# A change to a kernel

A Trainium2 kernel in raw Bass. Each change is traced through the code before it is run; then its result is given, and at the end why.

## The kernel

This version passes the check below. Parts that the changes do not touch are left out, as marked.

~~~python
from contextlib import ExitStack
import numpy as np
import concourse.bass as bass
from concourse import mybir
ALU = mybir.AluOpType
ACT = mybir.ActivationFunctionType
F32 = mybir.dt.float32
F32R = mybir.dt.float32r
BF16 = mybir.dt.bfloat16
I32 = mybir.dt.int32
AX_X = mybir.AxisListType.X
P = 128
BANK = 512
SLAB = 256
# ... lines 15 to 18 left out
        self.nc, self.at, self.end = nc, start, end
    def tile(self, name, shape, dtype=F32):
        size = {F32: 4, F32R: 4, I32: 4, BF16: 2}[dtype]
        for n in shape[1:]:
            size *= n
        t = self.nc.alloc_sbuf_tensor_at(name, list(shape), dtype, offset=self.at)
        self.at += (size + 31) // 32 * 32
        assert self.at <= self.end, (name, self.at, self.end)
        return t
# ... lines 28 to 32 left out
):
    TOK, DM = x.shape
    DI = conv_b.shape[0]
    NS = A_log.shape[1]
    R = W_dt.shape[0]
    HD = Wq.shape[1]
    DH = P
    NH = HD // DH
    INTER = gate_idx_T.shape[1]
    NLUT = lut.shape[0]
    NT = TOK // P
    KD = DM // P
    CT = DI // P
# ... lines 46 to 51 left out
    MW = [min(P, INTER - m * P) for m in range(FM)]
    with ExitStack() as ctx:
        sem = lambda name: ctx.enter_context(nc.semaphore(name))
        psum = ctx.enter_context(nc.psum_tensor("psum", [P, 8, BANK], F32))
        base = (nc.sbuf_base + 31) // 32 * 32
        top = nc.sbuf_usable_end // 32 * 32
        keep = SbufPlan(nc, base, top)
        ident = keep.tile("ident", [P, P])
# ... lines 60 to 72 left out
        convb_half = keep.tile("convb_half", [P, CT])
        bdt = keep.tile("bdt", [P, CT])
        dskip = keep.tile("dskip", [P, CT])
        alog = keep.tile("alog", [P, CT, NS])
        aneg = keep.tile("aneg", [P, CT, NS])
        carry = keep.tile("carry", [P, CT, NS])
        bq_t = keep.tile("bq_t", [P, NH])
# ... lines 80 to 87 stand in the diff
        xnT_at = keep.at
        xnT = keep.pair("xnT", [P, KD, TOK])
        def cursor(at, end=top):
            return SbufPlan(nc, at, end)
        mp = cursor(keep.at)
        wx = mp.pair("wx", [P, CT, R + 2 * NS])
        wdt = mp.pair("wdt", [P, DI])
        wout = mp.pair("wout", [P, CT, DM])
        xc = mp.tile("xc", [P, CT, TOK])
        inner_hi_t = mp.tile("inner_hi", [P, CT, TOK], F32R)
        raws = mp.at
        inner = (inner_hi_t, mp.tile("inner_lo", [P, CT, TOK], F32R))
        rp = cursor(raws, mp.at)
        wx_raw = rp.tile("wx_raw", [P, CT, R + 2 * NS])
        wdt_raw = rp.tile("wdt_raw", [P, DI])
        wout_raw = rp.tile("wout_raw", [P, CT, DM])
        building = mp.at
        dtu = mp.tile("dtu", [P, CT, TOK])
        rings_at = mp.at
        mp.at += 9 * 4 * TOK
# ... lines 108 to 118 stand in the diff
        pre = cursor(shared)
        win_raw = pre.tile("win_raw", [P, KD, 2 * DI])
        win = pre.pair("win", [P, KD, 2 * DI])
        taps = [pre.tile(f"taps{i}", [P, TOK]) for i in range(2)]
        tanh_xz = [pre.tile(f"tanh_xz{i}", [P, TOK]) for i in range(2)]
        sz2 = cursor(shared).tile("sz2", [P, CT, TOK])
        assert pre.at <= top - 4 * P
        dtin = cursor(xn_at).pair("dtin", [P, 1, TOK])
        softp = taps
        HALF = TOK // 2
# ... lines 129 to 171 left out
        qstage = [qstage0, cursor(late).tile("qstage1", [P, HH, NH, HTOK])]
        pT.append(cursor(top - 2 * 4 * NT * SLAB).pair("pT1", [P, NT, SLAB]))
        q_raw = [xn[:, i * NT // 2:(i + 1) * NT // 2].rearrange("p t c -> p (t c)").rearrange(
            "p (c t) -> p c t", c=NH) for i in range(2)]
        wgu_dram = [nc.dram_tensor(f"wgu_dram{i}", [P, KD, 2 * INTER], F32, kind="Internal").ap() for i in range(2)]
        wdn_dram = [nc.dram_tensor(f"wdn_dram{i}", [P, FM, DM], F32, kind="Internal").ap() for i in range(2)]
# ... lines 178 to 184 stand in the diff
        carried = sem("carried")
        q_start_stored, q_half_stored, q_end_stored = (
            sem(n) for n in ("q_start_stored", "q_half_stored", "q_end_stored"))
# ... lines 188 to 193 stand in the diff
        dve_own = sem("dve_own")
        act_own = sem("act_own")
        pool_own = sem("pool_own")
        ln_stats, ln_mv, ln_rstd, ln_xn, ln_turned, ln_hi, ln_lo = (
# ... lines 198 to 205 stand in the diff
         weighed, y_added, y_read, inner_f, inner_hi, inner_a_lo, inner_b_lo, op_made, res1) = (
            sem(n) for n in (
                "xz_made", "tap_mid", "conv_done", "tanh_done", "gated", "xc_hi", "xc_lo", "xd_made", "xd_hi",
                "xd_lo", "dtp_made", "softp_done", "relu_done", "dt_done", "dtu_done", "decay_done", "drive_done", "scanned", "weighed", "y_added", "y_read", "inner_f", "inner_hi",
                "inner_a_lo", "inner_b_lo", "op_made", "res1"))
        gu_made, f_tanhed, f_gated, f_mult, hid_hi, hid_lo, dn_made, f_res = (
            sem(n) for n in ("gu_made", "f_tanhed", "f_gated", "f_mult", "hid_hi", "hid_lo", "dn_made", "f_res"))
        (wq_split, w_split, q_hi, q_split, unit_made, unit_hi, unit_done, scored, max_done, exp_done, inv_done,
         normed, turned, pT_hi, pT_lo, pv_made, oT_hi, oT_lo, bo_added) = (
            sem(n) for n in (
# ... lines 216 to 218 left out
        x_t = x.rearrange("(t p) c -> p t c", p=P)
        out_t = out.rearrange("(t p) c -> p t c", p=P)
        f32 = lambda t: t.bitcast(F32)
        def product(e, acc, pairs, first=True, last=True):
            n = len(pairs)
            for i, ((wh, wl), (mh, ml)) in enumerate(pairs):
                e.matmul(acc, wh, mh, start=first and i == 0, stop=False)
                e.matmul(acc, wh, ml, start=False, stop=False)
                mm = e.matmul(acc, wl, mh, start=False, stop=last and i == n - 1)
            return mm
# ... lines 229 to 232 left out
        def split_lo(e, lo, src, hi):
            return e.tensor_tensor(lo, src, f32(hi), ALU.subtract)
        builds = []
        for kt in range(KD):
            for g, src in enumerate((gate_idx_T, up_idx_T)):
                for c in range(0, INTER, BW):
                    builds.append((wgu_dram, (slice(None), kt, slice(g * INTER + c, g * INTER + c + BW)),
                                   src[kt * P:(kt + 1) * P, c:c + BW], P, BW))
# ... lines 241 to 250 stand in the diff
            s, c = divmod(j, CT)
            return s % NS not in (0, NS - 1) and (c == CT - 1 or (c == 1 and s % 2 == 1))
        pool_upto_step = [sum(map(pool_weighs, range(j + 1))) for j in range(STEPS)]
# ... lines 254 to 273 left out
        def all_spilled(e):
            for i in range(3):
                e.wait_ge(spilled[i], 32 * ((NBUILD + 2 - i) // 3))
# ... lines 277 to 362 left out
        def load_w(e, n):
# ... lines 364 to 366 left out
            cols = slice(r * 2 * DH, (r + 1) * 2 * DH)
            src = Wo[cols, :] if name == "wo" else (Wk if name == "wk" else Wv)[:, cols]
            e.dma_start(w_raw[:], src.rearrange("(k p) n -> p k n", p=P)).then_inc(ld["w"], 16)
        def load_rows(e, s):
# ... lines 371 to 375 left out
            src = bc_dram.rearrange("(w n) t -> w n t", w=2)[:, n, half * HALF:(half + 1) * HALF]
            e.dma_start(rows[s % 3][:], src.rearrange("(o w) t -> o w t", o=1).broadcast_to(
# ... lines 378 to 421 stand in the diff
            load_wq(e, 0)
            load_w(e, 0)
# ... lines 424 to 442 left out
            for i in range(NT):
                e.wait_ge(f_res, NT + i + 1)
                e.dma_start(out_t[:, i], res[:, i]).then_inc(out_stored, 16)
            e.wait_ge(out_stored, 16 * NT)
        def turn_normed(e, L, g):
            e.wait_ge(ln_xn, NT * L + 2 * g + 2)
            if g >= 2 or (L, g) == (1, 1):
                e.wait_ge(ln_lo, 4 * L + (g if g < 2 else g - 1))
            for t in range(2):
                for k in range(KD):
# ... lines 453 to 461 stand in the diff
                if 3 <= m < 3 + CT:
                    e.wait_ge(conv_done, m - 2)
                if m >= 3 + CT:
                    e.wait_ge(gated, m - 2)
                for n in range(NB):
                    if m == 0:
                        e.wait_ge(ln_lo, 2 * n + 2)
                    mm = product(e, psum[:, slot(m) + n], [
# ... lines 470 to 502 stand in the diff
            for j in sum_order:
                s, c = divmod(j, CT)
# ... lines 505 to 508 left out
                e.matmul(psum[:, c], ident[:], src, start=s % NS == 0,
# ... lines 510 to 518 left out
        def way_out(e, i):
# ... lines 520 to 531 left out
            mm = product(e, psum[:, way_bank(i), 0:DM], [
# ... lines 533 to 539 left out
        def pe_ffn(e, f):
            Q = 2 * FM
            def gate_up(k):
# ... lines 543 to 547 left out
                for g in range(2):
                    mm = product(e, psum[0:MW[m], f_slot(k) + g], [
# ... lines 550 to 685 left out
        def _(e):
# ... lines 687 to 704 left out
        def act_mamba(e):
            slot = lambda n: 2 * (n % 3)
            two = lambda n: psum[:, slot(n):slot(n) + 2].rearrange("p a b -> p (a b)")
            def tap(m):
                e.wait_ge(xz_made, m + 1)
                if m >= 2:
                    e.wait_ge(gated, m - 1)
                nc.scalar.activation(taps[m % 2][:], two(m), ACT.Identity, bias=convb_half[:, m:m + 1],
                                     scale=convw_half[:, m, 1:2]).then_inc(tap_mid, 1)
            def tanh(m):
                if m >= 2:
                    e.wait_ge(gated, m - 1)
                if m < CT:
                    e.wait_ge(conv_done, m + 1)
                    nc.scalar.activation(tanh_xz[m % 2][:], taps[m % 2][:], ACT.Tanh).then_inc(tanh_done, 1)
                else:
                    e.wait_ge(xz_made, m + 1)
                    nc.scalar.activation(tanh_xz[m % 2][:], two(m), ACT.Tanh, scale=0.5).then_inc(tanh_done, 1)
            def xc_high(m):
                e.wait_ge(gated, m + 1)
                nc.scalar.activation(inner[0][:, m], xc[:, m], ACT.Copy).then_inc(xc_hi, 1)
            def x_dbl_high(m):
                e.wait_ge(xd_made, m + 1)
# ... lines 728 to 734 stand in the diff
                    e.wait_ge(gated, 2 * CT)
                e.wait_ge(dtp_made, c + 1)
# ... lines 737 to 767 stand in the diff
                s, c = divmod(j, CT)
                half = s // NS
                if j >= 2:
                    e.wait_ge(scanned, j - 1)
                nc.scalar.activation(decay[j % 2], dt[:, c, half * HALF:(half + 1) * HALF], ACT.Exp,
                                     scale=aneg[:, c, s % NS:s % NS + 1]).then_inc(decay_done, 1)
            def carry_state(j):
                s, c = divmod(j, CT)
                e.wait_ge(scanned, j + 1)
                nc.scalar.activation(carry[:, c, s:s + 1], state[j % 4][:, HALF - 1:HALF],
# ... lines 778 to 784 stand in the diff
                    e.wait_ge(weighed, dve_upto_step[CT * s - 1])
                nc.scalar.activation(c_psum, c_row[s % 3], ACT.Copy).then_inc(c_ready, 1)
# ... lines 787 to 802 left out
                inner_high(e, c, 1)
        def inner_high(e, c, half):
# ... lines 805 to 831 stand in the diff
                n, m = divmod(k, FM)
                w = MW[m]
# ... lines 834 to 836 left out
                nc.scalar.activation(f_tanh[k % 2][0:w], psum[0:w, f_slot(k)], ACT.Tanh,
                                     scale=0.5).then_inc(f_tanhed, 1)
# ... lines 839 to 847 left out
        def hid_high(e, f, k):
            n, m = divmod(k, FM)
            e.wait_ge(f_mult, 2 * FM * f + k + 1)
            nc.scalar.activation(hid[n][0][0:MW[m], m], f_prod[k % 2][0:MW[m]], ACT.Copy,
                                 scale=0.5).then_inc(hid_hi, 1)
# ... lines 853 to 857 left out
        def act_attention(e):
            def unit(u):
# ... lines 860 to 865 left out
                if kind == "K":
                    nc.scalar.activation(unit_target(u, 0), acc, ACT.Identity,
                                         bias=bk_t[:, a:a + 1]).then_inc(unit_hi, 1)
# ... lines 869 to 888 left out
            def value_hi(n):
# ... lines 890 to 892 left out
                nc.scalar.activation(dst[0], src, ACT.Identity,
                                     bias=bv_t[:, n // NT:n // NT + 1]).then_inc(oT_hi, 1)
# ... lines 895 to 917 left out
        def turned_views(n, t, a, b):
            c = (n % 2) * P
            dst = [p[:, a:b, c:c + P] for p in pT[n // 2 % 2]]
            src = psum[:, 4 + t % 2, 0:(b - a) * P].rearrange("p (j c) -> p j c", c=P)
            return dst, src
        def value_views(s):
            h, g = divmod(s, NT // 2)
            dst = [t[:, h % 2, g * SLAB:(g + 1) * SLAB] for t in oT[h // 2 % 2]]
# ... lines 926 to 931 stand in the diff
            act_layer_norm(e, 0)
            e.wait_ge(ld["wx"], 16)
            nc.scalar.activation(wx[0][:], wx_raw[:], ACT.Copy).then_inc(mw_hi, 1)
            e.wait_ge(ld["wdt"], 16)
            nc.scalar.activation(wdt[0][:], wdt_raw[:], ACT.Copy).then_inc(mw_hi, 1)
            e.wait_ge(ld["wout"], 16)
            nc.scalar.activation(wout[0][:], wout_raw[:], ACT.Copy).then_inc(mw_hi, 1)
# ... lines 939 to 956 left out
        def dve_layer_norm(e, L, ready, residual=lambda i: None):
            for g in range(NT // 2 + 2):
                if g < NT // 2:
                    residual(2 * g)
                    residual(2 * g + 1)
                    ln_statistics(e, L, g, ready)
                if 1 <= g <= NT // 2:
                    ln_normalise(e, L, g - 1)
                if g >= 2:
                    turned_low(e, L, g - 2)
        def turned_low(e, L, g):
# ... lines 968 to 999 stand in the diff
            def conv(m):
                t = taps[m % 2]
                e.wait_ge(tap_mid, m + 1)
                nc.vector.scalar_tensor_tensor(out=t[:, 1:TOK], in0=two(m)[:, 0:TOK - 1], scalar=convw_half[:, m, 0:1],
                                               in1=t[:, 1:TOK], op0=ALU.mult, op1=ALU.add).then_inc(dve_own, 1)
                own[0] += 1
                e.wait_ge(dve_own, own[0])
                nc.vector.scalar_tensor_tensor(out=t[:, 0:TOK - 1], in0=two(m)[:, 1:TOK], scalar=convw_half[:, m, 2:3],
                                               in1=t[:, 0:TOK - 1], op0=ALU.mult, op1=ALU.add).then_inc(conv_done, 1)
            def gate(m):
                e.wait_ge(tanh_done, m + 1)
                if m >= CT + 2:
                    e.wait_ge(xz_made, 2 * CT)
                src = taps[m % 2][:] if m < CT else two(m)
                dst = xc[:, m] if m < CT else sz2[:, m - CT]
                nc.vector.scalar_tensor_tensor(out=dst, in0=tanh_xz[m % 2][:], scalar=1.0, in1=src,
                                               op0=ALU.add, op1=ALU.mult).then_inc(gated, 1)
            def x_dbl_low():
                e.wait_ge(xd_hi, 1)
                nc.vector.tensor_tensor(dtin[1][:, 0, 0:TOK], two(2 * CT), f32(dtin[0][:, 0, 0:TOK]),
                                        ALU.subtract).then_inc(xd_lo, 1)
# ... lines 1021 to 1048 stand in the diff
                s, c = divmod(j, CT)
                e.wait_ge(decay_done, j + 1)
                e.wait_ge(drive_done, j + 1)
# ... lines 1052 to 1068 left out
            def dt_times_x(c, half):
                cols = slice(half * HALF, (half + 1) * HALF)
                e.wait_ge(dt_done, c + 1)
                nc.vector.tensor_tensor(dtu[:, c, cols], dt[:, c, cols], xc[:, c, cols], ALU.mult).then_inc(dtu_done, 1)
            def skip(c, half):
                cols = slice(half * HALF, (half + 1) * HALF)
# ... lines 1075 to 1077 left out
                nc.vector.scalar_tensor_tensor(out=dtu[:, c, cols], in0=xc[:, c, cols], scalar=dskip[:, c:c + 1],
                                               in1=psum[:, c], op0=ALU.mult, op1=ALU.add).then_inc(y_read, 1)
            def silu_gate(c, half):
                cols = slice(half * HALF, (half + 1) * HALF)
# ... lines 1082 to 1088 stand in the diff
            for j in range(steps + 1):
                s, c = divmod(j, CT)
                if j < steps:
                    scan(j)
# ... lines 1093 to 1119 left out
        own = [0]
# ... lines 1121 to 1178 left out
        def dve_attention(e):
# ... lines 1180 to 1235 left out
            for n in range(NH * NT):
# ... lines 1237 to 1245 left out
                if n < NT:
                    nc.vector.tensor_tensor(res[:, n], res[:, n], bo_row[:], ALU.add).then_inc(bo_added, 1)
            value_lo(NH * NT - 1)
            dve_layer_norm(e, 3, lambda i: (unit_done, unit_no[("O", NP - 1, i // 2)] + 1),
                           lambda i: None if i % 2 else unit(("O", NP - 1, i // 2)))
# ... lines 1251 to 1263 stand in the diff
            nc.vector.tensor_scalar(convb_half[:], convb[:], 0.5, None, ALU.mult).then_inc(small_done, 1)
            e.wait_ge(consts_made, 3)
            nc.vector.tensor_copy(ident_r[:], ident[:]).then_inc(consts_cast, 1)
            nc.vector.tensor_copy(ident_b[:], ident[:]).then_inc(consts_cast, 1)
# ... lines 1268 to 1272 left out
        def pool_rstd(e, L, g):
            two = slice(2 * g, 2 * g + 2)
# ... lines 1275 to 1285 left out
        def pool_lo(e, lo, src, hi, s):
            split_lo(nc.gpsimd, lo, src, hi).then_inc(s, 1)
        def pool_attention(e):
# ... lines 1289 to 1307 left out
            def q_piece(h, pc):
# ... lines 1309 to 1317 left out
                hi, lo = (t[:, pc * SLAB:(pc + 1) * SLAB].rearrange("p (t c) -> p t c", c=NH) for t in q[h % 2])
# ... lines 1319 to 1352 left out
                    split("wo", r, st - 12)
        @block.gpsimd
        def _(e):
            nc.gpsimd.memset(ident[:], 0.0).then_inc(pool_own, 1)
            nc.gpsimd.memset(causal[:], 0.0).then_inc(pool_own, 1)
            nc.gpsimd.memset(half_neg[:], -0.5).then_inc(consts_made, 1)
            e.wait_ge(pool_own, 2)
            pown[0] += 2
            nc.gpsimd.affine_select(out=ident[:], in_=ident[:], compare_op=ALU.not_equal, fill=1.0, base=0,
                                    pattern=[[-1, P]], channel_multiplier=1).then_inc(consts_made, 1)
# ... lines 1363 to 1400 stand in the diff
                pool_lo(e, inner[1][:, c, cols], dtu[:, c, cols], inner[0][:, c, cols], inner_a_lo)
            def pool_weigh(j):
# ... lines 1403 to 1407 left out
                nc.gpsimd.tensor_tensor(pool_weighted[n % 2], state[j % 4], c_row[j // CT % 3],
                                        ALU.mult).then_inc(pool_weighed, 1)
# ... lines 1410 to 1459 left out
~~~

## The check

Each version is built for the chip and then run in the instruction-level simulator with its race detector on. The run must end, and the outputs must be finite and agree with the reference within bounds. A version can fail by a data race, a semaphore race, a deadlock, NaN or inf, wrong values, a read of memory that it has not written, or a refusal by the build. The simulator fills memory that was never written with NaN and refuses most reads of bytes that still belong to an earlier tile.

## Change 1, to the kernel above

~~~diff
--- before.py
+++ after.py
@@ -80,8 +80,6 @@
         bk_t = keep.tile("bk_t", [P, NH])
         bv_t = keep.tile("bv_t", [P, NH])
         bo_row = keep.tile("bo_row", [P, DM])
-        lut_row = keep.tile("lut_row", [P, NLUT])
-        lut_step = keep.tile("lut_step", [P, NLUT // 2])
         res = keep.tile("res", [P, NT, DM])
         xn_at = keep.at
         xn = keep.tile("xn", [P, NT, DM])
@@ -108,11 +106,18 @@
         rings_end = mp.at
         bp = cursor(building, mp.at)
         BW = INTER // 2
-        idx_t = [bp.tile(f"idx{i}", [P, BW], I32) for i in range(2)]
-        bits = [[bp.tile(f"bit{k}_{i}", [P, BW], I32) for k in range(4)] for i in range(2)]
-        picked = [bp.tile(f"picked{i}", [P, BW]) for i in range(3)]
-        picks = [[bp.tile(f"pick{k}_{i}", [P, BW]) for k in range(1, NLUT // 2)] for i in range(2)]
-        pick = lambda b: [picked[b % 3]] + picks[b % 2]
+        KG, RG = 4, 32
+        KK = NLUT // KG
+        idx_t = [bp.tile(f"idx{i}", [P, KG * BW], I32) for i in range(2)]
+        idx_b = [bp.tile(f"idx_b{i}", [P, KG * BW], BF16) for i in range(2)]
+        masks = [[bp.tile(f"mask{k}_{i}", [P, KG * BW], BF16) for k in range(KK)] for i in range(2)]
+        lut_sel = bp.tile("lut_sel", [P, KK])
+        lut_rest = [bp.tile(f"lut_rest{i}", [P, KK]) for i in range(2)]
+        limbs = bp.tile("limbs", [P, 3, KK], BF16)
+        group = bp.tile("group", [P, 1])
+        same_row = bp.tile("same_row", [P, RG])
+        lutw = bp.tile("lutw", [P, 3 * KK, RG], BF16)
+        bp = cursor(mp.at - 3 * 2 * 4 * BW, mp.at)
         built = [bp.pair(f"built{i}", [P, BW]) for i in range(3)]
         bc = mp.tile("bc", [2 * NS, TOK])
         shared = mp.at
@@ -178,7 +183,7 @@
         bc_dram = nc.dram_tensor("bc_dram", [2 * NS, TOK], F32, kind="Internal").ap()
         q_dram = nc.dram_tensor("q_dram", [NH, P, NH * HTOK], F32, kind="Internal").ap()
         ld = {n: sem("ld_" + n) for n in (
-            "x", "win", "small", "scan", "lut", "bias", "wx", "wdt", "wout", "idx0", "idx1",
+            "x0", "x1", "x2", "x3", "win", "small", "scan", "lut", "bias", "wx", "wdt", "wout", "idx0", "idx1",
             "wgu", "wdn", "w", "wq0", "wq1", "q0", "q1", "rows0", "rows1", "rows2")}
         bc_copied, bc_stored, c_ready, pool_weighed = (
             sem(n) for n in ("bc_copied", "bc_stored", "c_ready", "pool_weighed"))
@@ -188,6 +193,7 @@
         wq_hi = sem("wq_hi")
         consts_made = sem("consts_made")
         ones_made = sem("ones_made")
+        group_made = sem("group_made")
         consts_cast = sem("consts_cast")
         out_stored = sem("out_stored")
         spilled = [sem(f"spilled{i}") for i in range(3)]
@@ -198,8 +204,9 @@
             sem(n) for n in ("ln_stats", "ln_mv", "ln_rstd", "ln_xn", "ln_turned", "ln_hi", "ln_lo"))
         win_hi, win_x_lo, win_z_lo = sem("win_hi"), sem("win_x_lo"), sem("win_z_lo")
         mw_hi, mw_lo = sem("mw_hi"), sem("mw_lo")
-        bits_done, act_picks, pool_picks, weight_picked, weight_hi, weight_lo = (
-            sem(n) for n in ("bits_done", "act_picks", "pool_picks", "weight_picked", "weight_hi", "weight_lo"))
+        lut_made, act_cast, pool_cast, masks_made, weight_made, weight_hi, weight_lo = (
+            sem(n) for n in ("lut_made", "act_cast", "pool_cast", "masks_made", "weight_made", "weight_hi",
+                             "weight_lo"))
         small_done = sem("small_done")
         (xz_made, tap_mid, conv_done, tanh_done, gated, xc_hi, xc_lo, xd_made, xd_hi, xd_lo, dtp_made,
          softp_done, relu_done, dt_done, dtu_done, decay_done, drive_done, scanned,
@@ -241,10 +248,21 @@
         for m in range(FM):
             builds.append((wdn_dram, (slice(0, MW[m]), m, slice(None)), down_idx_T[m * P:m * P + MW[m], :], MW[m], DM))
         NBUILD = len(builds)
-        PICKS = NLUT // 2
-        act_share = [4 if build[3:] == (P, BW) else 2 for build in builds]
-        act_upto = lambda b: sum(act_share[:b + 1])
-        pool_upto = lambda b: PICKS * (b + 1) - act_upto(b)
+        row_groups = lambda b: (builds[b][3] + RG - 1) // RG
+        idx_loads = lambda b: KG * (1 if builds[b][3] % RG == 0 else 2)
+        idx_upto = lambda b: 16 * sum(idx_loads(a) for a in range(b % 2, b + 1, 2))
+        def wide(t, b):
+            return t[:, 0:row_groups(b) * builds[b][4]]
+        def wait_cast(e, b):
+            if b % 2:
+                e.wait_ge(pool_cast, b // 2 + 1)
+            else:
+                e.wait_ge(act_cast, b // 2 + 1)
+        def wait_cast_inputs(e, b):
+            e.wait_ge(ld[f"idx{b % 2}"], idx_upto(b))
+            if b >= 2:
+                e.wait_ge(masks_made, KK * (b - 1))
+        dt_slot = lambda c: 2 * CT + 1 + c + c // 2
         STEPS = 2 * CT * NS
         LAG = 3
         def pool_weighs(j):
@@ -378,44 +396,58 @@
                 [P, 2, HALF])).then_inc(ld[f"rows{s % 3}"], 16)
         def load_indices(e, b):
             _, _, src, parts, cols = builds[b]
-            e.dma_start(idx_t[b % 2][0:parts, 0:cols], src).then_inc(ld[f"idx{b % 2}"], 16)
+            if b >= 2:
+                wait_cast(e, b - 2)
+            whole = parts // RG
+            for k in range(KG):
+                at = slice(k * RG, (k + 1) * RG)
+                e.dma_start(idx_t[b % 2][at, 0:whole * cols].rearrange("r (j c) -> r j c", c=cols),
+                            src[0:whole * RG].rearrange("(j r) c -> r j c", r=RG)).then_inc(ld[f"idx{b % 2}"], 16)
+                if parts > whole * RG:
+                    e.dma_start(idx_t[b % 2][k * RG:k * RG + parts - whole * RG, whole * cols:(whole + 1) * cols],
+                                src[whole * RG:parts]).then_inc(ld[f"idx{b % 2}"], 16)
+        def spill(e, b):
+            dram, where, _, parts, cols = builds[b]
+            e.wait_ge(weight_lo, b + 1)
+            for i, t in enumerate(built[b % 3]):
+                e.dma_start(dram[i][where], f32(t[0:parts, 0:cols])).then_inc(spilled[b % 3], 16)
         @block.sync
         def _(e):
-            e.dma_start(res[:], x_t).then_inc(ld["x"], 16)
+            for g in range(NT // 2):
+                e.dma_start(res[:, 2 * g:2 * g + 2], x_t[:, 2 * g:2 * g + 2]).then_inc(ld[f"x{g}"], 16)
             e.dma_start(win_raw[:], W_in.rearrange("(k p) n -> p k n", p=P)).then_inc(ld["win"], 16)
+            load_indices(e, 0)
+            load_indices(e, 1)
             with nc.allow_non_contiguous_dma(reason="small vectors"):
-                e.dma_start(lut_row[:], lut.rearrange("(o n) -> o n", o=1).broadcast_to([P, NLUT])).then_inc(ld["lut"], 16)
-                load_indices(e, 0)
                 e.dma_start(convw[:], conv_w.rearrange("(c p) o k -> p c (o k)", p=P)).then_inc(ld["small"], 16)
                 e.dma_start(convb[:], conv_b.rearrange("(c p) -> p c", p=P)).then_inc(ld["small"], 16)
-                load_indices(e, 1)
                 e.dma_start(wx_raw[:], W_x.rearrange("(c p) n -> p c n", p=P)).then_inc(ld["wx"], 16)
                 e.dma_start(wdt_raw[:], W_dt).then_inc(ld["wdt"], 16)
                 e.dma_start(wout_raw[:], W_out.rearrange("(c p) n -> p c n", p=P)).then_inc(ld["wout"], 16)
+                load_indices(e, 2)
+                load_indices(e, 3)
                 for t, v in ((bdt, b_dt), (dskip, D)):
                     e.dma_start(t[:], v.rearrange("(c p) -> p c", p=P)).then_inc(ld["scan"], 16)
                 e.dma_start(alog[:], A_log.rearrange("(c p) s -> p c s", p=P)).then_inc(ld["scan"], 16)
-                for t, v in ((bq_t, bq), (bk_t, bk), (bv_t, bv)):
-                    e.dma_start(t[:], v.rearrange("(c p) -> p c", p=P)).then_inc(ld["bias"], 16)
-                e.dma_start(bo_row[:], bo.rearrange("(o n) -> o n", o=1).broadcast_to([P, DM])).then_inc(ld["bias"], 16)
-            for b in range(2, NBUILD + 3):
+            for b in range(4, NBUILD + 3):
                 if b < NBUILD:
-                    e.wait_ge(bits_done, 4 * (b - 1))
                     load_indices(e, b)
-                if b >= 3:
-                    dram, where, _, parts, cols = builds[b - 3]
-                    e.wait_ge(weight_lo, b - 2)
-                    for i, t in enumerate(built[b % 3]):
-                        e.dma_start(dram[i][where], f32(t[0:parts, 0:cols])).then_inc(spilled[b % 3], 16)
-                if b == 2 * CT + 4:
+                spill(e, b - 4)
+                if b == 2 * CT + 3:
                     e.wait_ge(bc_copied, 1)
                     e.dma_start(bc_dram, bc[:]).then_inc(bc_stored, 16)
-            all_spilled(e)
+            spill(e, NBUILD - 1)
+            e.wait_ge(weight_made, NBUILD)
             e.wait_ge(bc_stored, 16)
             for s in range(3):
                 load_rows(e, s)
             e.wait_ge(dt_done, CT)
+            all_spilled(e)
             load_ffn_weights(e, 0)
+            with nc.allow_non_contiguous_dma(reason="small vectors"):
+                for t, v in ((bq_t, bq), (bk_t, bk), (bv_t, bv)):
+                    e.dma_start(t[:], v.rearrange("(c p) -> p c", p=P)).then_inc(ld["bias"], 16)
+                e.dma_start(bo_row[:], bo.rearrange("(o n) -> o n", o=1).broadcast_to([P, DM])).then_inc(ld["bias"], 16)
             for s in range(3, 2 * NS):
                 load_rows(e, s)
             e.wait_ge(op_made, NT)
@@ -453,9 +485,25 @@
                     mm = e.transpose(psum[:, turn_bank(L, g), (2 * t + k) * P:(2 * t + k + 1) * P],
                                      xn[:, 2 * g + t, k * P:(k + 1) * P], ident[:])
             mm.then_inc(ln_turned, 1)
+        def made_weight(e, b):
+            _, _, _, parts, cols = builds[b]
+            e.wait_ge(masks_made, KK * (b + 1))
+            if b == 0:
+                e.wait_ge(lut_made, 1)
+            if b >= 2:
+                e.wait_ge(weight_lo, b - 1)
+            else:
+                e.wait_ge(ln_lo, 3 + b)
+            for k in range(KK):
+                for l in range(3):
+                    for j in range(row_groups(b)):
+                        mm = e.matmul(psum[j * RG:(j + 1) * RG, 6 + b % 2, 0:cols], lutw[:, l * KK + k],
+                                      masks[b % 2][k][:, j * cols:(j + 1) * cols],
+                                      start=k == 0 and l == 0, stop=k == KK - 1 and l == 2)
+            mm.then_inc(weight_made, 1)
         def pe_mamba(e):
             slot = lambda n: 2 * (n % 3)
-            for m in range(2 * CT):
+            def xz(m):
                 if m in (0, CT):
                     e.wait_ge(win_hi, 1 + m // CT)
                     e.wait_ge(win_z_lo if m else win_x_lo, 1)
@@ -470,33 +518,61 @@
                         (cut(win, slice(None), k, slice(m * P, (m + 1) * P)),
                          cut(xnT, slice(None), k, slice(n * BANK, (n + 1) * BANK))) for k in range(KD)])
                 mm.then_inc(xz_made, 1)
-            e.wait_ge(mw_hi, 2)
-            e.wait_ge(mw_lo, 2)
-            for m, (a, b) in enumerate(((0, R), (R, R + 2 * NS))):
+            def x_dbl(m):
+                a, b, at = ((0, R, 2 * CT), (R, R + 2 * NS, 2 * CT + 3))[m]
                 if m == 0:
+                    e.wait_ge(mw_hi, 2)
+                    e.wait_ge(mw_lo, 2)
                     e.wait_ge(gated, 2 * CT - 2)
                     e.wait_ge(xc_lo, CT)
                 else:
-                    e.wait_ge(gated, 2 * CT - 1)
+                    e.wait_ge(xd_lo, 1)
                 for n in range(NB):
-                    mm = product(e, psum[0:b - a, slot(2 * CT + m) + n], [
+                    mm = product(e, psum[0:b - a, slot(at) + n], [
                         (cut(wx, slice(None), c, slice(a, b)),
                          cut(inner, slice(None), c, slice(n * BANK, (n + 1) * BANK))) for c in range(CT)])
                 mm.then_inc(xd_made, 1)
-            for c in range(CT):
-                e.wait_ge(xd_lo, 1)
+            def dt_raw(c):
                 if c == 0:
+                    e.wait_ge(xd_lo, 1)
+                    e.wait_ge(gated, 2 * CT - 1)
+                elif c == 1:
                     e.wait_ge(gated, 2 * CT)
-                elif c == 2:
-                    e.wait_ge(bc_copied, 1)
-                elif c == 3:
-                    e.wait_ge(relu_done, 1)
-                    e.wait_ge(softp_done, 1)
+                else:
+                    e.wait_ge(relu_done, c - 1)
+                    e.wait_ge(softp_done, c - 1)
                 for n in range(NB):
-                    mm = product(e, psum[:, slot(2 * CT + 2 + c) + n], [
+                    mm = product(e, psum[:, slot(dt_slot(c)) + n], [
                         (cut(wdt, slice(None), slice(c * P, (c + 1) * P)),
                          dtin_cut(n))])
                 mm.then_inc(dtp_made, 1)
+            made = lambda b: made_weight(e, b)
+            xz(0)
+            xz(1)
+            made(0)
+            xz(2)
+            made(1)
+            xz(3)
+            xz(4)
+            xz(5)
+            made(2)
+            xz(6)
+            made(3)
+            xz(7)
+            x_dbl(0)
+            made(4)
+            made(5)
+            dt_raw(0)
+            dt_raw(1)
+            made(6)
+            x_dbl(1)
+            made(7)
+            made(8)
+            dt_raw(2)
+            made(9)
+            dt_raw(3)
+            for b in range(10, NBUILD):
+                made(b)
             e.wait_ge(consts_cast, 2)
             e.wait_ge(relu_done, CT)
             e.wait_ge(softp_done, CT)
@@ -728,7 +804,7 @@
                 if m == 0:
                     nc.scalar.activation(dtin[0][:, 0, 0:TOK], two(2 * CT), ACT.Copy).then_inc(xd_hi, 1)
                 else:
-                    nc.scalar.activation(bc[:], two(2 * CT + 1)[0:2 * NS], ACT.Copy).then_inc(bc_copied, 1)
+                    nc.scalar.activation(bc[:], two(2 * CT + 3)[0:2 * NS], ACT.Copy).then_inc(bc_copied, 1)
             def softplus_part(c):
                 if c == 0:
                     e.wait_ge(ld["scan"], 48)
@@ -737,31 +813,65 @@
                 if c >= 2:
                     e.wait_ge(dt_done, c - 1)
                 t = softp[c % 2]
-                nc.scalar.activation(t[:], two(2 * CT + 2 + c), ACT.Abs, bias=bdt[:, c:c + 1]).then_inc(act_own, 1)
+                nc.scalar.activation(t[:], two(dt_slot(c)), ACT.Abs, bias=bdt[:, c:c + 1]).then_inc(act_own, 1)
                 e.wait_ge(act_own, 2 * c + 1)
                 nc.scalar.activation(t[:], t[:], ACT.Exp, scale=-1.0).then_inc(act_own, 1)
                 e.wait_ge(act_own, 2 * c + 2)
                 nc.scalar.activation(t[:], t[:], ACT.Ln, bias=ones_col[:]).then_inc(softp_done, 1)
-            e.wait_ge(small_done, 2)
+            def cast(b):
+                wait_cast_inputs(e, b)
+                nc.scalar.activation(wide(idx_b[b % 2], b), wide(idx_t[b % 2], b), ACT.Copy).then_inc(act_cast, 1)
+            def high(b):
+                _, _, _, parts, cols = builds[b]
+                e.wait_ge(weight_made, b + 1)
+                if b >= 3:
+                    e.wait_ge(spilled[b % 3], 32 * (b // 3))
+                nc.scalar.activation(built[b % 3][0][0:parts, 0:cols], psum[0:parts, 6 + b % 2, 0:cols],
+                                     ACT.Copy).then_inc(weight_hi, 1)
+            e.wait_ge(small_done, 1)
             e.wait_ge(ones_made, 1)
-            for b in range(NBUILD):
-                act_build(e, b)
-                if b < CT:
-                    tap(b)
-                if 1 <= b < CT + 1:
-                    tanh(b - 1)
-                if 2 <= b < CT + 2:
-                    xc_high(b - 2)
-                for m in {CT + 1: (4,), CT + 2: (5,), CT + 3: (6, 7)}.get(b, ()):
-                    tanh(m)
-                if b == 2 * CT:
-                    x_dbl_high(0)
-                if b == 2 * CT + 1:
-                    x_dbl_high(1)
-                    nc.scalar.preload_act_table_set("natural_log_exp_and_others")
-                if NBUILD - CT - 1 <= b < NBUILD - 1:
-                    softplus_part(b - NBUILD + CT + 1)
-            weight_high(e, NBUILD - 1)
+            cast(0)
+            tap(0)
+            tap(1)
+            tanh(0)
+            cast(2)
+            tap(2)
+            tanh(1)
+            xc_high(0)
+            tap(3)
+            tanh(2)
+            high(0)
+            xc_high(1)
+            tanh(3)
+            high(1)
+            xc_high(2)
+            tanh(4)
+            xc_high(3)
+            tanh(5)
+            cast(4)
+            high(2)
+            tanh(6)
+            high(3)
+            tanh(7)
+            cast(6)
+            x_dbl_high(0)
+            nc.scalar.preload_act_table_set("natural_log_exp_and_others")
+            high(4)
+            cast(8)
+            high(5)
+            softplus_part(0)
+            high(6)
+            x_dbl_high(1)
+            softplus_part(1)
+            high(7)
+            cast(10)
+            high(8)
+            softplus_part(2)
+            high(9)
+            cast(12)
+            softplus_part(3)
+            for b in range(10, NBUILD):
+                high(b)
             e.wait_ge(ld["scan"], 48)
             nc.scalar.activation(aneg[:], alog[:], ACT.Exp).then_inc(act_own, 1)
             def decay_of(j):
@@ -778,7 +888,8 @@
                                      ACT.Copy).then_inc(carried, 1)
             e.wait_ge(relu_done, CT)
             e.wait_ge(dt_done, CT)
-            e.wait_ge(small_done, 3)
+            e.wait_ge(small_done, 2)
+            e.wait_ge(weight_lo, NBUILD)
             def c_copy(s):
                 wait_rows(e, s)
                 if s:
@@ -805,27 +916,6 @@
             e.wait_ge(inner_f, CT * half + c + 1)
             cols = slice(half * HALF, (half + 1) * HALF)
             nc.scalar.activation(inner[0][:, c, cols], dtu[:, c, cols], ACT.Copy).then_inc(inner_hi, 1)
-        def act_build(e, b):
-            _, _, _, parts, cols = builds[b]
-            a = lambda t: t[0:parts, 0:cols]
-            e.wait_ge(bits_done, 4 * b + 1)
-            if b >= 2:
-                e.wait_ge(weight_picked, 7 * (b - 1))
-            if b >= 3:
-                e.wait_ge(weight_lo, b - 2)
-            for k in range(act_share[b]):
-                nc.scalar.activation(a(pick(b)[k]), a(bits[b % 2][0]), ACT.Identity,
-                                     bias=lut_row[0:parts, 2 * k:2 * k + 1],
-                                     scale=lut_step[0:parts, k:k + 1]).then_inc(act_picks, 1)
-            if b >= 1:
-                weight_high(e, b - 1)
-        def weight_high(e, b):
-            _, _, _, parts, cols = builds[b]
-            e.wait_ge(weight_picked, 7 * (b + 1))
-            if b >= 3:
-                e.wait_ge(spilled[b % 3], 32 * (b // 3))
-            nc.scalar.activation(built[b % 3][0][0:parts, 0:cols], picked[b % 3][0:parts, 0:cols],
-                                 ACT.Copy).then_inc(weight_hi, 1)
         def act_ffn(e, f):
             Q = 2 * FM
             for k in range(Q):
@@ -926,6 +1016,10 @@
             return dst, psum[:, job_bank(s), 0:SLAB]
         @block.scalar
         def _(e):
+            with nc.allow_non_contiguous_dma(reason="small vectors"):
+                table = lut.rearrange("(o n k) -> o n k", o=1, k=KG)
+                for k in range(KG):
+                    e.dma_start(lut_sel[k * RG:(k + 1) * RG], table[:, :, k].broadcast_to([RG, KK])).then_inc(ld["lut"], 16)
             e.wait_ge(ld["win"], 16)
             for cols in (slice(0, DI), slice(DI, 2 * DI)):
                 nc.scalar.activation(win[0][:, :, cols], win_raw[:, :, cols], ACT.Copy).then_inc(win_hi, 1)
@@ -968,32 +1062,38 @@
             e.wait_ge(ln_hi, 4 * L + g + 1)
             src, dst = turn_views(L, g)
             nc.vector.tensor_tensor(dst[1], src, f32(dst[0]), ALU.subtract).then_inc(ln_lo, 1)
-        def dve_bits(e, b):
-            dram, where, src, parts, cols = builds[b]
-            a = lambda t: t[0:parts, 0:cols]
-            e.wait_ge(ld[f"idx{b % 2}"], 16 * (b // 2 + 1))
+        def dve_masks(e, b):
+            wait_cast(e, b)
             if b >= 2:
-                e.wait_ge(weight_picked, 7 * (b - 1))
-                e.wait_ge(act_picks, act_upto(b - 2))
-                e.wait_ge(pool_picks, pool_upto(b - 2))
-            for k, t in enumerate(bits[b % 2]):
-                nc.vector.tensor_single_scalar(a(t), a(idx_t[b % 2]), 1 << k, ALU.bitwise_and).then_inc(bits_done, 1)
-        def dve_build(e, b):
-            if b + 1 < NBUILD:
-                dve_bits(e, b + 1)
-            dram, where, src, parts, cols = builds[b]
-            a = lambda t: t[0:parts, 0:cols]
-            pk, bt = pick(b), bits[b % 2]
-            e.wait_ge(act_picks, act_upto(b))
-            e.wait_ge(pool_picks, pool_upto(b))
-            e.wait_ge(bits_done, 4 * (b + 1))
-            n = 0
-            for level, step in ((1, 1), (2, 2), (3, 4)):
-                if n:
-                    e.wait_ge(weight_picked, 7 * b + n)
-                for k in range(0, PICKS, 2 * step):
-                    nc.vector.copy_predicated(a(pk[k]), a(bt[level]), a(pk[k + step])).then_inc(weight_picked, 1)
-                    n += 1
+                e.wait_ge(weight_made, b - 1)
+            for k in range(KK):
+                nc.vector.tensor_scalar(wide(masks[b % 2][k], b), wide(idx_b[b % 2], b), float(KG * k), group[:, 0:1],
+                                        ALU.subtract, ALU.is_equal).then_inc(masks_made, 1)
+        def dve_weight_low(e, b):
+            _, _, _, parts, cols = builds[b]
+            hi, lo = (t[0:parts, 0:cols] for t in built[b % 3])
+            e.wait_ge(weight_hi, b + 1)
+            nc.vector.tensor_tensor(lo, psum[0:parts, 6 + b % 2, 0:cols], f32(hi), ALU.subtract).then_inc(weight_lo, 1)
+        def dve_lut(e):
+            nc.vector.tensor_reduce(same_row[:], ident[:].rearrange("p (k r) -> p r k", r=RG), AX_X,
+                                    ALU.add).then_inc(dve_own, 1)
+            own[0] += 1
+            e.wait_ge(ld["lut"], 16 * KG)
+            rest = lut_sel
+            for l in range(3):
+                nc.vector.tensor_copy(limbs[:, l], rest[:]).then_inc(dve_own, 1)
+                own[0] += 1
+                e.wait_ge(dve_own, own[0])
+                if l < 2:
+                    nc.vector.tensor_tensor(lut_rest[l][:], rest[:], limbs[:, l], ALU.subtract).then_inc(dve_own, 1)
+                    own[0] += 1
+                    rest = lut_rest[l]
+                    e.wait_ge(dve_own, own[0])
+            n = 3 * KK
+            nc.vector.tensor_tensor(
+                lutw[:], same_row[:].rearrange("p (o r) -> p o r", o=1).broadcast_to([P, n, RG]),
+                limbs[:].rearrange("p l (k o) -> p (l k) o", o=1).broadcast_to([P, n, RG]),
+                ALU.mult).then_inc(lut_made, 1)
         def dve_mamba(e):
             slot = lambda n: 2 * (n % 3)
             two = lambda n: psum[:, slot(n):slot(n) + 2].rearrange("p a b -> p (a b)")
@@ -1021,28 +1121,63 @@
             def relu_part(c):
                 e.wait_ge(dtp_made, c + 1)
                 e.wait_ge(act_own, 2 * c + 1)
-                nc.vector.tensor_scalar(dt[:, c], two(2 * CT + 2 + c), bdt[:, c:c + 1], 0.0,
+                nc.vector.tensor_scalar(dt[:, c], two(dt_slot(c)), bdt[:, c:c + 1], 0.0,
                                         ALU.add, ALU.max).then_inc(relu_done, 1)
             def add_parts(c):
                 e.wait_ge(softp_done, c + 1)
                 e.wait_ge(relu_done, c + 1)
                 nc.vector.tensor_tensor(dt[:, c], dt[:, c], softp[c % 2][:], ALU.add).then_inc(dt_done, 1)
-            for b in range(NBUILD):
-                dve_build(e, b)
-                if b < CT:
-                    conv(b)
-                if 1 <= b < CT + 1:
-                    gate(b - 1)
-                for m in {CT + 1: (4,), CT + 2: (5,), CT + 3: (6, 7)}.get(b, ()):
-                    gate(m)
-                if b == 2 * CT:
-                    x_dbl_low()
-                if b == 2 * CT + 1:
-                    e.wait_ge(ld["scan"], 48)
-                if NBUILD - CT - 1 <= b < NBUILD - 1:
-                    relu_part(b - NBUILD + CT + 1)
-                if b >= NBUILD - CT:
-                    add_parts(b - NBUILD + CT)
+            e.wait_ge(group_made, KG)
+            mask, low = (lambda b: dve_masks(e, b)), (lambda b: dve_weight_low(e, b))
+            mask(0)
+            mask(1)
+            conv(0)
+            conv(1)
+            gate(0)
+            conv(2)
+            gate(1)
+            conv(3)
+            gate(2)
+            low(0)
+            gate(3)
+            mask(2)
+            low(1)
+            gate(4)
+            mask(3)
+            gate(5)
+            mask(4)
+            low(2)
+            gate(6)
+            mask(5)
+            low(3)
+            gate(7)
+            x_dbl_low()
+            mask(6)
+            low(4)
+            mask(7)
+            low(5)
+            e.wait_ge(ld["scan"], 48)
+            relu_part(0)
+            mask(8)
+            low(6)
+            relu_part(1)
+            add_parts(0)
+            mask(9)
+            low(7)
+            low(8)
+            mask(10)
+            relu_part(2)
+            add_parts(1)
+            mask(11)
+            low(9)
+            relu_part(3)
+            add_parts(2)
+            mask(12)
+            low(10)
+            add_parts(3)
+            mask(13)
+            for b in range(11, NBUILD):
+                low(b)
             e.wait_ge(act_own, 2 * CT + 1)
             nc.vector.tensor_scalar(aneg[:], aneg[:], -1.0, None, ALU.mult).then_inc(small_done, 1)
             def scan(j):
@@ -1082,7 +1217,7 @@
                 e.wait_ge(y_read, CT * half + c + 1)
                 nc.vector.scalar_tensor_tensor(out=dtu[:, c, cols], in0=dtu[:, c, cols], scalar=0.5,
                                                in1=sz2[:, c, cols], op0=ALU.mult, op1=ALU.mult).then_inc(inner_f, 1)
-            e.wait_ge(weight_lo, NBUILD)
+            all_spilled(e)
             for c in range(CT):
                 dt_times_x(c, 0)
             steps = 2 * CT * NS
@@ -1251,13 +1386,13 @@
         @block.vector
         def _(e):
             nc.vector.memset(ones_col[:], 1.0).then_inc(ones_made, 1)
-            dve_layer_norm(e, 0, lambda i: (ld["x"], 16))
+            for k in range(KG):
+                nc.vector.memset(group[k * RG:(k + 1) * RG], float(k)).then_inc(group_made, 1)
+            e.wait_ge(consts_made, 2)
+            dve_lut(e)
+            dve_layer_norm(e, 0, lambda i: (ld[f"x{i // 2}"], 16))
             e.wait_ge(win_hi, 1)
             split_lo(nc.vector, win[1][:, :, 0:DI], win_raw[:, :, 0:DI], win[0][:, :, 0:DI]).then_inc(win_x_lo, 1)
-            e.wait_ge(ld["lut"], 16)
-            pairs = lut_row[:].rearrange("p (a b) -> p a b", b=2)
-            nc.vector.tensor_tensor(lut_step[:], pairs[:, :, 1], pairs[:, :, 0], ALU.subtract).then_inc(small_done, 1)
-            dve_bits(e, 0)
             e.wait_ge(ld["small"], 32)
             nc.vector.tensor_scalar(convw_half[:], convw[:], 0.5, None, ALU.mult).then_inc(dve_own, 1)
             own[0] += 1
@@ -1363,38 +1498,30 @@
             nc.gpsimd.affine_select(out=causal[:], in_=causal[:], compare_op=ALU.is_ge, fill=MASKED, base=0,
                                     pattern=[[-1, P]], channel_multiplier=1).then_inc(consts_made, 1)
             pool_layer_norm(e, 0)
-            e.wait_ge(small_done, 1)
-            mamba_weights = ((wx, wx_raw), (wdt, wdt_raw), (wout, wout_raw))
-            for b in range(NBUILD + 2):
-                if b < NBUILD:
-                    _, _, _, parts, cols = builds[b]
-                    a = lambda t: t[0:parts, 0:cols]
-                    e.wait_ge(bits_done, 4 * b + 1)
-                    if b >= 2:
-                        e.wait_ge(weight_picked, 7 * (b - 1))
-                    for k in range(act_share[b], PICKS):
-                        nc.gpsimd.tensor_scalar(a(pick(b)[k]), a(bits[b % 2][0]), lut_step[0:parts, k:k + 1],
-                                                lut_row[0:parts, 2 * k:2 * k + 1], ALU.mult,
-                                                ALU.add).then_inc(pool_picks, 1)
-                if b >= 2:
-                    _, _, _, parts, cols = builds[b - 2]
-                    a = lambda t: t[0:parts, 0:cols]
-                    e.wait_ge(weight_hi, b - 1)
-                    src = built[(b - 2) % 3]
-                    pool_lo(e, a(src[1]), a(picked[(b - 2) % 3]), a(src[0]), weight_lo)
-                if b == 0:
-                    e.wait_ge(win_hi, 2)
-                    pool_lo(e, win[1][:, :, DI:2 * DI], win_raw[:, :, DI:2 * DI], win[0][:, :, DI:2 * DI], win_z_lo)
-                if b < 3:
-                    w, raw = mamba_weights[b]
-                    e.wait_ge(mw_hi, b + 1)
-                    pool_lo(e, w[1][:], raw[:], w[0][:], mw_lo)
-                if 3 <= b < 3 + CT:
-                    if b == 3:
-                        e.wait_ge(mw_lo, 3)
-                    e.wait_ge(xc_hi, b - 2)
-                    pool_lo(e, inner[1][:, b - 3], xc[:, b - 3], inner[0][:, b - 3], xc_lo)
-            all_spilled(e)
+            def cast(b):
+                wait_cast_inputs(e, b)
+                nc.gpsimd.tensor_scalar(wide(idx_b[b % 2], b), wide(idx_t[b % 2], b), 1.0, 0.0, ALU.mult,
+                                        ALU.add).then_inc(pool_cast, 1)
+            def mamba_low(n):
+                w, raw = ((wx, wx_raw), (wdt, wdt_raw), (wout, wout_raw))[n]
+                e.wait_ge(mw_hi, n + 1)
+                pool_lo(e, w[1][:], raw[:], w[0][:], mw_lo)
+            def xc_low(m):
+                if m == 0:
+                    e.wait_ge(mw_lo, 3)
+                e.wait_ge(xc_hi, m + 1)
+                pool_lo(e, inner[1][:, m], xc[:, m], inner[0][:, m], xc_lo)
+            e.wait_ge(win_hi, 2)
+            cast(1)
+            pool_lo(e, win[1][:, :, DI:2 * DI], win_raw[:, :, DI:2 * DI], win[0][:, :, DI:2 * DI], win_z_lo)
+            for n in range(3):
+                mamba_low(n)
+            cast(3)
+            for m in range(CT):
+                xc_low(m)
+            for b in range(5, NBUILD, 2):
+                cast(b)
+            e.wait_ge(weight_made, NBUILD)
             def inner_low(c, half):
                 e.wait_ge(inner_hi, CT * half + c + 1)
                 cols = slice(half * HALF, (half + 1) * HALF)
~~~

### Trace

1. Hunks in diff order.
- `lut_row` and `lut_step` leave `keep`.
- The `bp` arena gets wide `idx_t`, `idx_b`, `masks`, `lut_sel`, `lut_rest`, `limbs`, `group`, `same_row` and `lutw`; `built` moves to the arena's end.
- `ld["x"]` becomes `x0..x3`; `group_made`, `lut_made`, `act_cast`, `pool_cast`, `masks_made` and `weight_made` are new.
- Sync: four-copy index loads, `spill`, later bias loads, `load_rows` before `all_spilled`.
- PE: `made_weight` into banks 6 and 7, reordered `xz`/`x_dbl`/`dt_raw`, `dt_slot`.
- ACT: explicit sequence of `cast`, `high`, `tap`, `tanh`; the LUT DMA is issued there.
- DVE: `dve_masks`, `dve_weight_low`, `dve_lut`, explicit sequence. Pool: odd casts, and `weight_made` instead of `all_spilled`.

2. Sizes. `mask(13)` with `low` up to `NBUILD` and two k-blocks per transpose bank give KD=2, 8 wide builds and FM=6, so NBUILD=14. CT=4, NT=8 and TOK=1024 follow from `x0..x3`. INTER is not printed. KK is 4 if NLUT is 16, as the old four bits imply.

3. Arena. The old span is dtu 16384 + rings 36864 = 53248 bytes. With BW=344 as an example: `idx_t` 2×5504, `idx_b` 2×2752, `masks` 8×2752, small tiles 1056 (lut_sel 32, rests 64, limbs 32, group 32, same_row 128, lutw 768). The sum is 39584. `built` begins at 53248−8256=44992, so the two parts do not meet. The reserve `3 * 2 * 4 * BW` has no rounding, while `tile` rounds each size to 32. If 4·BW is not a multiple of 32 (BW=341: 8184 reserved against 6×1376=8256) the six tiles do not fit the reserve. INTER is in no printed line, so this stays a conditional risk.

4. LUT algebra. `lut_sel[k*RG:...]` takes `table[:, :, k]`, that is lut[4n+k] on partition group k. `same_row[p, r]` sums ident over the four groups, giving 1 where p%32=r. The mask k is `idx - 4k == group`. The product over 128 partitions selects lut[4k+group] for row r of row group j, and `idx_t` columns j·cols hold row j·32+r. Three bf16 limbs cover 24 bits; each residual is exact, and one index matches one entry. Values agree.

5. First writes. `group` has four memsets at partitions 0, 32, 64 and 96, closed by `e.wait_ge(group_made, KG)`. `ident` is closed by `consts_made, 2`: half_neg and ident are Pool increments 1 and 2, and causal comes third on that queue. In `dve_lut`, each copy and subtract is followed by `e.wait_ge(dve_own, own[0])`, which includes the reduce. PE waits `lut_made`.

6. Does the ragged last build read unwritten indices? If parts=48, group 1 has 16 rows loaded, and rows 16 to 31 of each block are stale. Build 11 wrote columns 0 to 1023 of the same `idx_t[1]`, so the bytes are old valid indices. Rows past `parts` of PSUM are not read by `high` or `low`.

7. Index semaphores. `load_indices(b)` waits for the cast of b−2, which itself waited for the full `idx_upto(b-2)`. So no two builds' copies share a count in flight. `idx_upto(2)` = 16·(4+4) = 128, matching 8 copies. The last odd build adds 8 copies if ragged, as `idx_loads` says.

8. Masks and idx_b reuse. Cast b waits `KK*(b-1)`, the masks of b−2; mask b waits `weight_made, b-1`, the product of b−2. For b=2 these are 4 and 1.

9. PSUM. Bank 6+b%2 is first held by layer-norm turns; g=2 and g=3 wait `ln_lo` 1 and 2, so two turn slots alternate. The `turn_bank` line is unseen; waits 3 and 4 match even and odd turns being consumed. Each j starts its own quadrant, and the PSUM page says `first_mm` clears only the bank × written quadrants. The order `weight_made` → `high` → `weight_hi` → `low` → `weight_lo, b-1` → product b keeps one engine per bank. Outputs start at 0, 32, 64 and 96, which the tensor-engine page allows as column tiles.

10. Slots 0 to 5. dt_slot gives 9, 10, 12, 13, hence banks 0, 2, 0, 2. dt_raw(0) follows gated 7 (xz 6 in bank 0), and dt_raw(1) gated 8. dt_raw(2) waits relu 1 and softp 1; dt_raw(3) waits 2 and 2. x_dbl(0) uses bank 4 after gated 6; x_dbl(1), slot 11, reuses bank 4 after `xd_lo, 1`. `two(2 * CT + 3)` in `x_dbl_high(1)` matches.

11. Deadlock, start. SP load 2 waits act_cast 1; ACT cast(0) needs small_done 1 and weights wx, wdt, wout, all issued earlier. SP load 3 waits pool_cast 1; Pool cast(1) needs win_hi 2. DVE mask(0) and mask(1) then pass. PE made(0) after xz(1) needs masks 4 and ln_lo 3. DVE low(0) follows gate(2), which needs tanh(2); ACT reaches high(0) after it.

12. Middle. ACT cast(4) needs mask(2) and load 4; mask(2) needs weight_made 1. mask(4) needs made(2), which wants masks 12 and weight_lo 1. gate(6) needs xz 8, PE's xz(7) wants gated 5. high(3) wants spill 0, which SP reaches after load 4. cast(8) wants mask(6), itself after cast(6) and made(4). SP at b=11 waits `bc_copied`: x_dbl_high(1) sits after high(6), which needs no spill later than 3. relu_part(1) wants act_own 3 after it.

13. End. cast(12) wants mask(10) and load 12 (after cast 10). made(10) follows dt_raw(3), wanting relu 2 and softp 2. mask(12) wants weight_made 11, mask(13) wants 12; made(12) wants weight_lo 11, and low(10) precedes mask(13). high(13) wants spilled[1] at 128: spills 1, 4, 7, 10, all issued. Sync spills 0 to 12 in the loop and 13 after. No cycle appears.

14. Reuse of the arena by the scan. DVE's `all_spilled` precedes dtu, so writers depending on dtu or `scanned` are ordered. Rows are loaded after `weight_made, NBUILD` with spills possibly in flight, and ACT's first two decays follow only `weight_lo, NBUILD`. `built` covers about the last two 4 KiB rings. The ring layout is in left-out lines; placement of `built` at the end is safe if rows and decay sit before it. With BW=344, the old `built` sat at about 37152 to 45408. Not settled by printed lines.

15. Counts. small_done is now convb_half 1 and aneg 2, and ACT waits 1 then 2. act_own stays at two for each softplus before its final wait `2 * CT + 1`. The `ld["x"]` key is gone; the only printed wait now names `x{i // 2}`.

16. Forecast: the printed protocol holds in values, counts and order. The residual risks are the unrounded reserve for `built` (a build refusal) and early decay or rows beside the last spills (a data race). The riskiest new access is PE reading `masks`, closed by `e.wait_ge(masks_made, KK * (b + 1))` and, for reuse, `e.wait_ge(weight_made, b - 1)`. A pass is expected.

Verdict before the run: it passes the check (chance of passing: 71 in 100).

### Result

The version passed the check. It also gave the right result on a Trainium2 chip.

## Why change 1 passed

A near version failed with a data race:

~~~text
RaceCondition: Serialization hazard (Pool instruction with Q7 core 2 writing SBUF partitions 32-47 then Pool instruction with Q7 core 0 writing SBUF partitions 32-47): the earlier instruction is Pool instruction #6 and engine Pool is only synchronized with Pool instructions through #4 when the current instruction issues; two Q7 cores both reading, or both writing, the same 16 SBUF partitions at the same time can corrupt data and hang the Pool engine (seen on trn2 hardware). Make the Pool engine wait for the earlier instruction's completion before it issues the current one.
Earlier instruction:
[cut]
~~~

From that version to this one:

~~~diff
--- before.py
+++ after.py
@@ -1387,4 +1387,6 @@
         def _(e):
             nc.vector.memset(ones_col[:], 1.0).then_inc(ones_made, 1)
+            for k in range(KG):
+                nc.vector.memset(group[k * RG:(k + 1) * RG], float(k)).then_inc(group_made, 1)
             e.wait_ge(consts_made, 2)
             dve_lut(e)
@@ -1489,6 +1491,4 @@
             nc.gpsimd.memset(ident[:], 0.0).then_inc(pool_own, 1)
             nc.gpsimd.memset(causal[:], 0.0).then_inc(pool_own, 1)
-            for k in range(KG):
-                nc.gpsimd.memset(group[k * RG:(k + 1) * RG], float(k)).then_inc(group_made, 1)
             nc.gpsimd.memset(half_neg[:], -0.5).then_inc(consts_made, 1)
             e.wait_ge(pool_own, 2)
~~~

The place that could most easily have broken is the setup of the new `group` tile. Its four writes, `group[k * RG:(k + 1) * RG]`, start at partitions 0, 32, 64 and 96.

In the near version Pool issued them right after `nc.gpsimd.memset(causal[:], 0.0)`, before `e.wait_ge(pool_own, 2)`. Pool's Q7 cores count from the operand's start partition. Core 2 of a memset starting at 0 writes partitions 32-47, and so does core 0 of the `k = 1` memset. The message names exactly those cores and partitions. The earlier instruction is likely the `causal` memset; the message as printed does not name its operand.

The rule, that two Q7 cores must not write the same 16 partitions at once, comes from the message. The GPSIMD page supports half of it: consecutive Pool instructions are no barrier between cores. Different tiles do not help, since the hazard is on partitions.

Here `nc.vector.memset(group[k * RG:(k + 1) * RG], float(k))` puts the writes on VectorE, which has no Q7 cores. `e.wait_ge(group_made, KG)` then orders all four before the first mask reads `group[:, 0:1]`. The Pool memsets left in the printed block use whole tiles, and `pool_own` is awaited before `affine_select` rewrites `ident` and `causal`.

The trace in hindsight. The forecast was right. Steps 7 to 13 carried it: their recounted semaphore values, slots and the 14 builds hold.

Step 5 closed `group` by `group_made` alone and never asked which engine writes at 32, 64 and 96, so the near version's fault was not considered.

Step 14 is false in "follow only `weight_lo, NBUILD`": ACT also waits `relu_done, CT`, `dt_done, CT` and `small_done, 2`. None of these waits for the last three spills (`high(13)` reaches back only to spill 10), so its doubt stood.

Step 2 is wrong to draw CT=4 from `x0..x3`: these give NT=8 and TOK=1024, while CT=4 follows from the calls `xz(0)` to `xz(7)`. Its KK=4 was conditional on NLUT, step 3 used an example BW, and steps 9 and 14 rested on left-out bank and ring lines. The pass settles the feared build refusal over the unrounded reserve, and the simulator reported no race beside the last spills.

To carry over. When a change adds engine writes that start at partition 32, 64 or 96, check whether Pool issues them: a neighbouring Pool instruction with another start partition that writes the same 16 partitions does so with other Q7 cores, and the two need a wait or an explicit drain between them.
